# Alternate-job DMA transposes of the attention probabilities with two source and two destination buffers, and later value products for those jobs

A Trainium2 kernel in raw Bass, reviewed for correctness before it was run.

## The reference

~~~python
import numpy as np
import jax
import jax.numpy as jnp
def _softmax(x, axis=-1):
    return jax.nn.softmax(x, axis=axis)
def _gelu(x):
    return jax.nn.gelu(x, approximate=True)
def _silu(x):
    return jax.nn.silu(x)
def _sigmoid(x):
    return jax.nn.sigmoid(x)
def _layernorm(x, axis=-1, eps=1e-05):
    m = jnp.mean(x, axis=axis, keepdims=True)
    v = jnp.var(x, axis=axis, keepdims=True)
    return (x - m) / jnp.sqrt(v + eps)
def _scatter_add(tgt, idx, src, axis=0):
    return tgt.at[idx].add(src)
def _segment_sum(src, seg, n):
    return jax.ops.segment_sum(src, seg, n)
kernel_name = 'mk_xattn_ffn_d1_seqx_r2_16bc8c'
def setup_inputs(seed: int=0):
    np.random.seed(seed)
    _w = jnp.asarray
    def _rec_inputs():
        import jax
        import jax.numpy as jnp
        _rk = jax.random.key(seed)
        x = -0.0003929 + 0.9999 * jax.random.normal(jax.random.fold_in(_rk, 1), (4, 1024, 1024), jnp.float32)
        _lenS = 1024 - jax.random.randint(jax.random.fold_in(_rk, 7), (4,), 0, max(1, 1024 // 4) + 1, jnp.int32)
        _lenS2 = 1024 - jax.random.randint(jax.random.fold_in(_rk, 8), (4,), 0, max(1, 1024 // 4) + 1, jnp.int32)
        _ctx_2048P = jax.random.normal(jax.random.fold_in(_rk, 11), (4, 16, 1024), jnp.float32)
        _ctx_2048c = jax.random.dirichlet(jax.random.fold_in(_rk, 511), 0.3 * jnp.ones((16,), jnp.float32), (4, 1024))
        _ctx_2048t = jnp.einsum('bsk,bkd->bsd', _ctx_2048c, _ctx_2048P)
        _ctx_2048t = _ctx_2048t * jax.lax.rsqrt(jnp.mean(jnp.square(_ctx_2048t)) + 1e-12) * 0.953939
        ctx_2048 = 2.81802e-05 + 1.00001 * (_ctx_2048t + 0.3 * jax.random.normal(jax.random.fold_in(_rk, 611), (4, 1024, 1024), jnp.float32))
        return (x, ctx_2048)
    x, ctx_2048 = _rec_inputs()
    def _L0_xattn_setup():
        import jax, jax.numpy as jnp
        import numpy as np
        HIDDEN = 1024
        NUM_HEADS = 16
        HEAD_DIM = HIDDEN // NUM_HEADS
        CHUNK = 512
        SCALE = HEAD_DIM ** (-0.5)
        def _chunked_causal_attention(q, k, v):
            B, H, S, D = q.shape
            n_chunks = S // CHUNK
            kc = k.reshape(B, H, n_chunks, CHUNK, D).transpose(2, 0, 1, 3, 4)
            vc = v.reshape(B, H, n_chunks, CHUNK, D).transpose(2, 0, 1, 3, 4)
            j0s = jnp.arange(n_chunks) * CHUNK
            q_idx = jnp.arange(S)[:, None]
            k_off = jnp.arange(CHUNK)[None, :]
            out0 = jnp.zeros_like(q)
            m0 = jnp.full((B, H, S, 1), -jnp.inf, dtype=q.dtype)
            s0 = jnp.zeros((B, H, S, 1), dtype=q.dtype)
            def step(carry, inputs):
                out, m, s = carry
                kj, vj, j0 = inputs
                scores = jnp.einsum('bhqd,bhkd->bhqk', q, kj) * SCALE
                causal = j0 + k_off > q_idx
                scores = jnp.where(causal[None, None], -jnp.inf, scores)
                chunk_max = scores.max(axis=-1, keepdims=True)
                new_m = jnp.maximum(m, chunk_max)
                exp_old = jnp.exp(m - new_m)
                exp_c = jnp.exp(scores - new_m)
                new_s = s * exp_old + exp_c.sum(axis=-1, keepdims=True)
                out = out * (s / new_s) * exp_old + jnp.einsum('bhqk,bhkd->bhqd', exp_c / new_s, vj)
                return ((out, new_m, new_s), None)
            (out, _, _), _ = jax.lax.scan(step, (out0, m0, s0), (kc, vc, j0s))
            return out
        key = jax.random.key(seed)
        kq, kk, kv = jax.random.split(key, 3)
        B, S = (2, 2048)
        return {'query': jax.random.normal(kq, (B, S, HIDDEN), dtype=jnp.float32), 'key': jax.random.normal(kk, (B, S, HIDDEN), dtype=jnp.float32), 'value': jax.random.normal(kv, (B, S, HIDDEN), dtype=jnp.float32)}
    _L0_xattn_all = _L0_xattn_setup()
    _L0_xattn_in = {k: v for k, v in _L0_xattn_all.items() if k in ()}
    del _L0_xattn_all
    def _L0_ffn_setup():
        import jax, jax.numpy as jnp
        import numpy as np
        NBITS = 4
        OUT_F = 1024
        IN_F = 1024
        def _bit_ste(w, nbits):
            step = float(2 ** nbits - 1)
            w = jnp.clip(w, -1.0, 1.0)
            return jnp.round(jnp.abs(w) * step) / step * jnp.sign(w)
        key = jax.random.key(seed)
        ks = jax.random.split(key, 6)
        ex = np.arange(NBITS - 1, -1, -1)
        exps = jnp.asarray(2.0 ** ex / (2.0 ** NBITS - 1), dtype=jnp.float32)
        inp = {'input': jax.random.normal(ks[0], (8, 1024, IN_F), dtype=jnp.float32), 'pweight': jax.random.normal(ks[1], (OUT_F, IN_F, NBITS), dtype=jnp.float32), 'nweight': jax.random.normal(ks[2], (OUT_F, IN_F, NBITS), dtype=jnp.float32), 'exps': exps, 'bexps': exps, 'mask_weight': jnp.ones((NBITS,), dtype=jnp.float32), 'scale': jnp.array([0.05], dtype=jnp.float32), 'pbias': jax.random.uniform(ks[3], (OUT_F, NBITS), dtype=jnp.float32, minval=0.0, maxval=float(2 ** NBITS - 1)) // 1.0 % 2.0, 'nbias': jax.random.uniform(ks[4], (OUT_F, NBITS), dtype=jnp.float32, minval=0.0, maxval=float(2 ** NBITS - 1)) // 1.0 % 2.0, 'biasscale': jnp.array([0.05], dtype=jnp.float32)}
        return inp
    _L0_ffn_all = _L0_ffn_setup()
    _L0_ffn_in = {k: v for k, v in _L0_ffn_all.items() if k in ('pweight', 'nweight', 'exps', 'bexps', 'mask_weight', 'scale', 'pbias', 'nbias', 'biasscale')}
    del _L0_ffn_all
    return {'x': x, 'ctx_2048': ctx_2048, 'L0_ffn_pweight': _L0_ffn_in['pweight'], 'L0_ffn_nweight': _L0_ffn_in['nweight'], 'L0_ffn_exps': _L0_ffn_in['exps'], 'L0_ffn_bexps': _L0_ffn_in['bexps'], 'L0_ffn_mask_weight': _L0_ffn_in['mask_weight'], 'L0_ffn_scale': _L0_ffn_in['scale'], 'L0_ffn_pbias': _L0_ffn_in['pbias'], 'L0_ffn_nbias': _L0_ffn_in['nbias'], 'L0_ffn_biasscale': _L0_ffn_in['biasscale']}
def reference(x, ctx_2048, L0_ffn_pweight, L0_ffn_nweight, L0_ffn_exps, L0_ffn_bexps, L0_ffn_mask_weight, L0_ffn_scale, L0_ffn_pbias, L0_ffn_nbias, L0_ffn_biasscale):
    import jax
    import jax.numpy as jnp
    def _L0_xattn_ref(query, key, value):
        import jax, jax.numpy as jnp
        import numpy as np
        HIDDEN = 1024
        NUM_HEADS = 16
        HEAD_DIM = HIDDEN // NUM_HEADS
        CHUNK = 512
        SCALE = HEAD_DIM ** (-0.5)
        def _chunked_causal_attention(q, k, v):
            B, H, S, D = q.shape
            n_chunks = S // CHUNK
            kc = k.reshape(B, H, n_chunks, CHUNK, D).transpose(2, 0, 1, 3, 4)
            vc = v.reshape(B, H, n_chunks, CHUNK, D).transpose(2, 0, 1, 3, 4)
            j0s = jnp.arange(n_chunks) * CHUNK
            q_idx = jnp.arange(S)[:, None]
            k_off = jnp.arange(CHUNK)[None, :]
            out0 = jnp.zeros_like(q)
            m0 = jnp.full((B, H, S, 1), -jnp.inf, dtype=q.dtype)
            s0 = jnp.zeros((B, H, S, 1), dtype=q.dtype)
            def step(carry, inputs):
                out, m, s = carry
                kj, vj, j0 = inputs
                scores = jnp.einsum('bhqd,bhkd->bhqk', q, kj) * SCALE
                causal = j0 + k_off > q_idx
                scores = jnp.where(causal[None, None], -jnp.inf, scores)
                chunk_max = scores.max(axis=-1, keepdims=True)
                new_m = jnp.maximum(m, chunk_max)
                exp_old = jnp.exp(m - new_m)
                exp_c = jnp.exp(scores - new_m)
                new_s = s * exp_old + exp_c.sum(axis=-1, keepdims=True)
                out = out * (s / new_s) * exp_old + jnp.einsum('bhqk,bhkd->bhqd', exp_c / new_s, vj)
                return ((out, new_m, new_s), None)
            (out, _, _), _ = jax.lax.scan(step, (out0, m0, s0), (kc, vc, j0s))
            return out
        B, S, _ = query.shape
        q = query.reshape(B, S, NUM_HEADS, HEAD_DIM).transpose(0, 2, 1, 3)
        k = key.reshape(B, S, NUM_HEADS, HEAD_DIM).transpose(0, 2, 1, 3)
        v = value.reshape(B, S, NUM_HEADS, HEAD_DIM).transpose(0, 2, 1, 3)
        out = _chunked_causal_attention(q, k, v)
        return out.transpose(0, 2, 1, 3).reshape(B, S, HIDDEN)
    def _L0_ffn_ref(input, pweight, nweight, exps, bexps, mask_weight, scale, pbias, nbias, biasscale):
        import jax, jax.numpy as jnp
        import numpy as np
        NBITS = 4
        OUT_F = 1024
        IN_F = 1024
        def _bit_ste(w, nbits):
            step = float(2 ** nbits - 1)
            w = jnp.clip(w, -1.0, 1.0)
            return jnp.round(jnp.abs(w) * step) / step * jnp.sign(w)
        temp = 1.0
        mask = jax.nn.sigmoid(mask_weight)
        soft = jax.nn.sigmoid(temp * pweight) - jax.nn.sigmoid(temp * nweight)
        weight = jnp.einsum('oin,n->oi', soft, exps * mask) * scale[0]
        bias_raw = jnp.einsum('on,n->o', pbias - nbias, bexps)
        bias = _bit_ste(bias_raw, NBITS) * biasscale[0]
        return jnp.einsum('bsi,oi->bso', input, weight) + bias
    x = x + _L0_xattn_ref(_layernorm(x, axis=-1), ctx_2048, ctx_2048)
    x = x + _L0_ffn_ref(_layernorm(x, axis=-1), L0_ffn_pweight, L0_ffn_nweight, L0_ffn_exps, L0_ffn_bexps, L0_ffn_mask_weight, L0_ffn_scale, L0_ffn_pbias, L0_ffn_nbias, L0_ffn_biasscale)
    return x
_drawn_inputs = setup_inputs
def setup_inputs(seed=0):
    import zlib
    import numpy as np
    out = dict(_drawn_inputs(seed))
    spreads = {'L0_ffn_mask_weight': (1.0, 0.6)}
    factors = {'L0_ffn_bexps': 4.447, 'L0_ffn_pbias': 4.604, 'L0_ffn_nbias': 4.522}
    for name, (base, spread) in spreads.items():
        noise = np.random.default_rng([zlib.crc32(name.encode()), seed]).standard_normal(out[name].shape)
        drawn = base * np.exp(spread * noise) if base else spread * noise
        out[name] = jnp.asarray(drawn.astype(out[name].dtype))
    for name, factor in factors.items():
        out[name] = (out[name] * factor).astype(out[name].dtype)
    return out
~~~

## The kernel before

This version passed the check below.

Parts that the change does not touch are left out, as marked.

~~~python
import math
from contextlib import ExitStack
import concourse.bass as bass
from concourse import mybir
ALU = mybir.AluOpType
ACT = mybir.ActivationFunctionType
AX_X = mybir.AxisListType.X
F32 = mybir.dt.float32
F16 = mybir.dt.float16
BF16 = mybir.dt.bfloat16
P = 128
B, SEQ, DM = 4, 1024, 1024
NT = SEQ // P
TILES = B * NT
RING = 7
H, D = 16, 64
KT_N = DM // P
NBITS = 4
EPS = 1e-5
SCALE = D ** -0.5
P_SCALE = 1024.0
MASKED = -1e30
ROUND = 1.5 * 2 ** 23
GROUP = 4
GROUPS = H // GROUP
HPJ = [4, 4, 2, 2, 1, 1, 1, 1]
HEAD_STRIDE = [128, 256, 512, 512, 1024, 1024, 1024, 1024]
V_PLACES, K_PLACES = 10, 9
WCH = 256
CHUNKS = 32
UNITS = CHUNKS // 2
PAIRS = 6
class Job:
    def __init__(self, n, t, q, chunk0, turned):
        self.n, self.t, self.q = n, t, q
        self.i = t % NT
        self.heads = HPJ[self.i]
        self.head0 = q * self.heads
        self.keys = (self.i + 1) * P
        self.par = n % 2
        self.blocks = blocks = self.heads * (self.i + 1)
        self.d = turned if self.heads < 3 and t > 3 and q > 0 and q % 3 == 0 else None
        count = -(-blocks // 4) if self.d is None else 0
        size = -(-blocks // count) if count else 0
        self.chunks = [(chunk0 + c, range(size * c, min(size * c + size, blocks))) for c in range(count)]
        self.group = GROUPS * t + self.head0 // GROUP
        self.opens_group = self.head0 % GROUP == 0
        self.closes_group = (self.head0 + self.heads) % GROUP == 0
JOBS, FIRST = [], []
for _t in range(TILES):
    FIRST.append(len(JOBS))
    for _q in range(H // HPJ[_t % NT]):
        JOBS.append(Job(len(JOBS), _t, _q, sum(len(j.chunks) for j in JOBS), sum(j.d is not None for j in JOBS)))
FIRST.append(len(JOBS))
TURNED = [j for j in JOBS if j.d is not None]
LAST_OF_GROUP = [j.n for j in JOBS if j.closes_group]
def steps(t):
    return FIRST[t + 1] - FIRST[t]
def batch_end(t):
    return FIRST[(t // NT + 1) * NT]
def linear_plan(t):
    if t == 3:
        return [(0, 4, 4)]
    if t == 4:
        return [(1, 2, 14)]
    return [(t - 3, 0, steps(t))] if 4 < t < TILES else []
def y_plan(t):
    if t < 3 or t >= TILES:
        return []
    if t == 3:
        return [0, 1]
    return [t - 2] + ([t - 1] if t == TILES - 1 else [])
TAIL = TILES - 3
MATMULS = 2 * 3 * KT_N
def matmuls_at(t, s):
    out = []
    for k, s0, n in linear_plan(t):
        if s0 <= s < s0 + n:
            out.append((k, MATMULS * (s - s0) // n, MATMULS * (s - s0 + 1) // n))
    return out
Y_HI, Y_LO = {4: 0, 8: 0, 16: 0}, {4: 1, 8: 2, 16: 2}
C_HI, C_LO = {4: 1, 8: 2, 16: 4}, {4: 2, 8: 4, 16: 6}
Q_STEPS = {4: (0, 1, 2, 3), 8: (1, 2, 4, 6), 16: (3, 5, 8, 11)}
LOADS = {4: (2, 2), 8: (4, 4), 16: (9, 9)}
SWAP = {4: (0, 2), 8: (2, 6), 16: (6, 14)}
BIAS_JOBS = (4, 5)
BIAS = {4: 2, 8: 4, 16: 9}
Y_LATE = {1: (6, 7, 7), TILES - 2: (12, 13, 14)}
# ... lines 89 to 93 left out
def late_in(t):
    return [k for k in y_plan(t) if k in Y_LATE]
def y_at(t, s, part):
    return [k for k in y_plan(t)
            if s == (Y_LATE[k][part] if k in Y_LATE else (Y_HI, Y_LO)[part - 1][steps(t)])]
def turn_k_step(t):
    return 12 if steps(t) == 16 and t % NT < NT - 1 else steps(t) - 1
def low_on_pool(t):
    return t > 3 and steps(t) > 4
def by_dma(t):
    return (t + 1) // 2
def reached(eng, s, value):
    if value > 0:
        eng.wait_ge(s, value)
def build(nc, x, ctx_in, weights_in, exps, bexps, mask_weight, scale, pbias, nbias, biasscale, out):
    x_t = x.rearrange("b (i p) d -> (b i) p d", p=P)
    c_t = ctx_in.rearrange("b (i p) d -> (b i) p d", p=P)
    out_t = out.rearrange("b (i p) d -> (b i) p d", p=P)
    with ExitStack() as stack:
        def sb(name, shape, dt):
            return stack.enter_context(nc.sbuf_tensor(name, shape, dt))
        def sem(name):
            return stack.enter_context(nc.semaphore(name))
        wt = sb("wt", [P, 2, KT_N, DM], F16)
        v16 = sb("v16", [P, V_PLACES, H, 2 * D], F16)
        kt16 = sb("kt16", [P, K_PLACES, H, P], F16)
        ring = sb("ring", [P, RING, DM], F32)
        pd = sb("pd", [P, 2, 2 * 8 * P], F16)
        cin = sb("cin", [P, DM], F32)
        norm32 = sb("norm32", [P, DM], F32)
        q16 = sb("q16", [P, H, 2 * D], F16)
        qt = sb("qt", [P, 2, H, P], F16)
        qs = sb("qs", [P, H, P], F16)
        p32 = sb("p32", [P, 2, 8 * P], F32)
        pt = sb("pt", [P, 2, 2 * 8, P], F16)
        att = sb("att", [P, 2, GROUP, D], F32)
        y16 = sb("y16", [P, 2, KT_N, P], F16)
        yt = sb("yt", [P, 2, 2 * KT_N, P], F16)
        bias_row = sb("bias_row", [P, DM], F32)
        id32 = sb("id32", [P, P], F32)
        id16 = sb("id16", [P, P], F16)
        idb = sb("idb", [P, P], BF16)
        maskb = sb("maskb", [P, P], BF16)
        half_neg = sb("half_neg", [P, 1], F32)
        mx = sb("mx", [P, 2, GROUP], F32)
        rowsum = sb("rowsum", [P, 2, H], F32)
        rinv = sb("rinv", [P, 2, GROUP], F32)
        stats = sb("stats", [P, 2, 12], F32)
        mv = sb("mv", [P, 2, 2], F32)
        rstd = sb("rstd", [P, 2, 3], F32)
        small = sb("small", [P, 18], F32)
        bvec = sb("bvec", [P, 8], F32)
        p16 = pd[:, 0]
        ptd = pd[:, 1].rearrange("p (k c) -> p k c", c=P)
        def chunk_place(places):
            return places.bitcast(F32).rearrange("p (a n k) -> p a n k", a=2, n=NBITS)
        pairs = [chunk_place(v16[:, 8:10].rearrange("p a h c -> p (a h c)")),
                 chunk_place(kt16[:, 7:9].rearrange("p a h c -> p (a h c)")),
                 chunk_place(kt16[:, 5:7].rearrange("p a h c -> p (a h c)")),
                 chunk_place(v16[:, 6:8].rearrange("p a h c -> p (a h c)")),
                 chunk_place(pd[:, :, :].rearrange("p a c -> p (a c)")),
                 chunk_place(yt[:, :, :, :].rearrange("p a k c -> p (a k c)"))]
        coef_diag = ring[:, 6, 0:NBITS * P].rearrange("p (n q) -> p n q", n=NBITS)
        swapped = v16[:, 2]
        ones32 = y16[:, 0, 0:2, :].bitcast(F32).rearrange("p a b -> p (a b)")
        bits = y16[:, 1, 0, :].bitcast(F32).rearrange("p (a n) -> p a n", a=2)
        bdiag = kt16[:, 4].rearrange("p h c -> p (h c)").bitcast(F32).rearrange("p (j q) -> p j q", j=8)
        coef = small[:, 14:18]
        def weight_cols(part, u):
            half, k = divmod(u, KT_N)
            return wt[:, part, k, 2 * WCH * half:2 * WCH * (half + 1)]
        slot = stack.enter_context(nc.psum_tensor("slot", [P, 2, 1024], F32))
        ptb = stack.enter_context(nc.psum_tensor("ptb", [P, 2, 512], F32))
        obank = stack.enter_context(nc.psum_tensor("obank", [P, 4, P], F32))
        ffnb = stack.enter_context(nc.psum_tensor("ffnb", [P, 512], F32))
        oacc = obank[:, 0:2, :].rearrange("p a b -> p (a b)").rearrange("p (h d) -> p h d", d=D)
        first_kt = slot[:, 0, :].bitcast(F16).rearrange("p (h c) -> p h c", c=P)
        first_qt = slot[:, 1, :].bitcast(F16).rearrange("p (h c) -> p h c", c=P)
        first_qs = ptb[:, :, :].rearrange("p a b -> p (a b)").bitcast(F16).rearrange("p (h c) -> p h c", c=P)
        x_in = [sem(f"x_in{r}") for r in range(4)]
        c_in = sem("c_in")
        q_in = [sem(f"q_in{r}") for r in range(2)]
        qs_in = [sem(f"qs_in{r}") for r in range(2)]
        k_in = [sem(f"k_in{r}") for r in range(2)]
        y_in = [sem(f"y_in{r}") for r in range(2)]
        w_in = [sem(f"w_in{r}") for r in range(PAIRS)]
        out_done = [sem(f"out_done{r}") for r in range(4)]
        small_in = sem("small_in")
        s_done, mx_ready, p_done = sem("s_done"), sem("mx_ready"), sem("p_done")
        t_done, hi_done, lo_done, pv_done = sem("t_done"), sem("hi_done"), sem("lo_done"), sem("pv_done")
        p16_hi, p16_lo, pt_in = sem("p16_hi"), sem("p16_lo"), sem("pt_in")
        osb_done = sem("osb_done")
        rinv_ready, x1_ready = sem("rinv_ready"), sem("x1_ready")
        q_stats, q_mv, q_rs, q_norm, q_hi, q_lo = (sem("q_" + n) for n in ("stats", "mv", "rs", "norm", "hi", "lo"))
        y_stats, y_mv, y_rs, y_norm, y_hi, y_lo = (sem("y_" + n) for n in ("stats", "mv", "rs", "norm", "hi", "lo"))
        c_hi, c_lo = sem("c_hi"), sem("c_lo")
        bias_added, ffn_done, res_done = sem("bias_added"), sem("ffn_done"), sem("res_done")
        th_ready, d_ready, w_sub, w_summed, w_hi, w_lo = (
            sem("w_" + n) for n in ("tanh", "diff", "sub", "summed", "hi", "lo"))
        pool_const, coef_tanh, coef_step, bias_step = (
            sem(n) for n in ("pool_const", "coef_tanh", "coef_step", "bias_step"))
        bias_summed, bias_out = sem("bias_summed"), sem("bias_out")
        q_swapped, first_turned, first_out = sem("q_swapped"), sem("first_turned"), sem("first_out")
        block = stack.enter_context(nc.Block())
        @block.sync
        def _(sp):
            def load_x(t):
                if t >= RING:
                    sp.wait_ge(out_done[(t - RING) % 4], 16 * ((t - RING) // 4 + 1))
                elif t >= 6:
                    sp.wait_ge(w_lo, UNITS)
                sp.dma_start(ring[:, t % RING, :], x_t[t]).then_inc(x_in[t % 4], 16)
            def load_c(t):
                reached(sp, c_lo, t)
                sp.dma_start(cin[:, :], c_t[t]).then_inc(c_in, 16)
            def load_w(w):
                reached(sp, w_summed, w - PAIRS + 1)
                sp.dma_start(pairs[w % PAIRS], weights_in[w]).then_inc(w_in[w % PAIRS], 16)
            def turn_k(t):
                sp.wait_ge(c_lo, t + 1)
                if t >= K_PLACES:
                    sp.wait_ge(s_done, batch_end(t - K_PLACES))
                elif t >= 5:
                    sp.wait_ge(w_lo, UNITS)
                sp.dma_start_transpose(kt16[:, t % K_PLACES], v16[:, t % V_PLACES]).then_inc(k_in[t % 2], 16)
            def turn_q(t):
                sp.wait_ge(q_lo, t + 1)
                if t >= 2:
                    sp.wait_ge(s_done, FIRST[t - 1])
                sp.dma_start_transpose(qt[:, t % 2], q16[:, :, :]).then_inc(q_in[t % 2], 16)
            def turn_p(j):
                sp.wait_ge(p16_lo, j.d + 1)
                if j.d > 0:
                    sp.wait_ge(pv_done, TURNED[j.d - 1].n + 1)
                sp.dma_start_transpose(ptd[:, 0:2 * j.blocks], p16[:, 0:2 * P * j.blocks]).then_inc(pt_in, 16)
            def swap_q(t, half):
                heads = slice(H // 2 * half, H // 2 * (half + 1))
                sp.wait_ge(q_in[t % 2], 16 * by_dma(t))
                if t > 0:
                    sp.wait_ge(s_done, FIRST[t - 1] + steps(t - 1) // 2 * (half + 1))
                sp.dma_start(qs[0:D, heads], qt[D:P, t % 2, heads]).then_inc(qs_in[half], 16)
                sp.dma_start(qs[D:P, heads], qt[0:D, t % 2, heads]).then_inc(qs_in[half], 16)
            def turn_y(k):
                sp.wait_ge(y_lo, k + 1)
                if k < 2:
                    sp.wait_ge(w_summed, CHUNKS)
                else:
                    sp.wait_ge(ffn_done, 2 * (k - 2) + 2)
                sp.dma_start_transpose(yt[:, k % 2], y16[:, :, :, :].rearrange("p a k c -> p (a k) c")
                                       ).then_inc(y_in[k % 2], 16)
            def store(k):
                sp.wait_ge(res_done, 2 * k + 2)
                sp.dma_start(out_t[k], ring[:, k % RING, :]).then_inc(out_done[k % 4], 16)
            load_x(0)
            load_c(0)
# ... lines 249 to 293 left out
            for r in range(4):
                sp.wait_ge(out_done[r], 16 * TILES // 4)
        @block.tensor
        def _(pe):
            def scores(j):
# ... lines 299 to 302 left out
                elif t > 0 and j.q in (0, steps(t) // 2):
                    pe.wait_ge(qs_in[0 if j.q == 0 else 1], 32 * t)
                if t > 0 and j.q == 0:
                    pe.wait_ge(k_in[t % 2], 16 * by_dma(t))
                place0 = t - i
                for hh in range(j.heads):
                    h, base = j.head0 + hh, hh * HEAD_STRIDE[i]
                    first = 0
                    while first <= i:
# ... lines 312 to 318 left out
                        first = end
                    last = pe.matmul(slot[:, j.par, base + i * P:base + (i + 1) * P], idb[:, :], maskb[:, :],
                                     start=False, stop=True, skip_group_check=True)
                last.then_inc(s_done, 1)
            def transpose_p(j):
                if j.d is None:
                    pe.wait_ge(p_done, j.n + 1)
                for c, blocks in j.chunks:
                    reached(pe, lo_done, c - 1)
                    for at, k in enumerate(blocks):
                        last = pe.transpose(ptb[:, c % 2, at * P:(at + 1) * P], p32[:, j.par, k * P:(k + 1) * P],
                                            id32[:, :])
                    last.then_inc(t_done, 1)
            def values(j):
                if j.opens_group:
                    reached(pe, osb_done, j.group)
                if j.n + 1 in BIAS_JOBS:
                    pe.wait_ge(bias_out, j.n + 2 - BIAS_JOBS[0])
                if j.d is None:
                    pe.wait_ge(lo_done, j.chunks[-1][0] + 1)
                else:
                    pe.wait_ge(pt_in, 16 * (j.d + 1))
                turned = pt[:, j.par] if j.d is None else ptd
                for hh in range(j.heads):
                    h = j.head0 + hh
                    for blk in range(j.i + 1):
                        k = hh * (j.i + 1) + blk
                        v = v16[:, (j.t - j.i + blk) % V_PLACES, h]
                        dst = oacc[:, h % GROUP, :]
                        pe.matmul(dst, turned[:, k, :], v[:, 0:D], start=blk == 0, stop=False, skip_group_check=True)
                        pe.matmul(dst, turned[:, k, :], v[:, D:2 * D], start=False, stop=False,
                                  skip_group_check=True)
                        last = pe.matmul(dst, turned[:, j.blocks + k, :], v[:, 0:D], start=False, stop=blk == j.i,
                                         skip_group_check=True)
                last.then_inc(pv_done, 1)
            def linear(k, m0, m1, spare=None):
                for m in range(m0, m1):
                    half, r = divmod(m, 3 * KT_N)
                    term, kk = divmod(r, KT_N)
                    a, c = ((0, 0), (1, 0), (0, 1))[term]
                    if m == 0:
                        pe.wait_ge(y_in[k % 2], 16 * (k // 2 + 1))
                        if k == 0:
                            pe.wait_ge(w_lo, UNITS)
                    dst = ffnb[:, :] if spare is None or half == 0 else spare
                    if r == 0 and (spare is None or k > TAIL or half == 0):
                        reached(pe, res_done, 2 * k + half - (k > TAIL))
                    last = pe.matmul(dst, yt[:, k % 2, a * KT_N + kk, :], wt[:, c, kk, half * 512:half * 512 + 512],
                                     start=r == 0, stop=r == 3 * KT_N - 1)
                    if r == 3 * KT_N - 1:
                        last.then_inc(ffn_done, 1)
            def bias_part(r):
                pe.wait_ge(bias_step, 18)
                pe.wait_ge(osb_done, JOBS[BIAS_JOBS[r] - 2].group + 1)
                for k in range(4):
                    last = pe.matmul(obank[:, k, :], ones32[:, :], bdiag[:, 4 * r + k, :], start=True, stop=True)
                last.then_inc(bias_summed, 1)
            def weights(u):
# ... lines 377 to 379 left out
                for w in (2 * u, 2 * u + 1):
                    if w % 2:
                        pe.wait_ge(d_ready, u + 1)
                    else:
                        pe.wait_ge(w_sub, u + 1)
                    diff = pairs[w % PAIRS][:, 0]
# ... lines 386 to 394 left out
            pe.wait_ge(pool_const, 11)
            pe.wait_ge(c_lo, 1)
            first_transposes(first_kt, v16[:, 0])
            pe.wait_ge(q_lo, 1)
            first_transposes(first_qt, q16)
            pe.wait_ge(q_swapped, 2)
            first_transposes(first_qs, swapped)
            scores(JOBS[0])
            scores(JOBS[1])
            for j in JOBS:
                if j.n + 2 < len(JOBS):
                    scores(JOBS[j.n + 2])
                if j.n > 1:
                    values(JOBS[j.n - 2])
                transpose_p(j)
                if j.n < UNITS:
                    weights(j.n)
                if j.n in BIAS_JOBS:
                    bias_part(j.n - BIAS_JOBS[0])
                for k, m0, m1 in matmuls_at(j.t, j.q):
                    linear(k, m0, m1)
            values(JOBS[-2])
            values(JOBS[-1])
            pe.wait_ge(p_done, len(JOBS))
            for k in range(TAIL, TILES):
                linear(k, 0, MATMULS, slot[:, 0, 0:512])
        @block.scalar
        def _(act):
            def exponentials(j):
                act.wait_ge(mx_ready, j.n + 1)
                if j.n > 1 and JOBS[j.n - 2].d is not None:
                    act.wait_ge(p16_lo, JOBS[j.n - 2].d + 1)
                for hh in range(j.heads):
                    base = hh * HEAD_STRIDE[j.i]
                    last = nc.scalar.activation(
                        p32[:, j.par, hh * j.keys:(hh + 1) * j.keys], slot[:, j.par, base:base + j.keys],
                        ACT.Exp, bias=mx[:, j.par, hh:hh + 1], scale=1.0,
                        accum_out=rowsum[:, j.t % 2, j.head0 + hh:j.head0 + hh + 1])
                last.then_inc(p_done, 1)
                if j.d is not None:
                    act.wait_ge(p_done, j.n + 1)
                    reached(act, pt_in, 16 * j.d)
                    size = P * j.blocks
                    nc.scalar.activation(p16[:, 0:size], p32[:, j.par, 0:size], ACT.Copy, scale=P_SCALE
                                         ).then_inc(p16_hi, 1)
            def high_parts(j):
                reached(act, pv_done, j.n - 1)
                for c, blocks in j.chunks:
                    act.wait_ge(t_done, c + 1)
                    nc.scalar.activation(pt[:, j.par, blocks.start:blocks.stop, :],
                                         ptb[:, c % 2, 0:P * len(blocks)].rearrange("p (k c) -> p k c", c=P),
                                         ACT.Copy, scale=P_SCALE).then_inc(hi_done, 1)
            def q_split(t):
                act.wait_ge(q_norm, t + 1)
                if t == 1:
                    act.wait_ge(first_turned, 2)
                elif t > 1:
                    act.wait_ge(q_in[(t - 1) % 2], 16 * by_dma(t - 1))
                nc.scalar.copy(q16[:, :, 0:D], norm32[:, :].rearrange("p (h d) -> p h d", d=D)).then_inc(q_hi, 1)
            def c_split(t):
                act.wait_ge(c_in, 16 * (t + 1))
                if t >= V_PLACES:
                    act.wait_ge(pv_done, batch_end(t - V_PLACES))
                elif t >= 6:
                    act.wait_ge(w_lo, UNITS)
                nc.scalar.copy(v16[:, t % V_PLACES, :, 0:D], cin[:, :].rearrange("p (h d) -> p h d", d=D)
                               ).then_inc(c_hi, 1)
            def y_split(k):
                act.wait_ge(y_norm, k + 1)
                if k > 0:
                    act.wait_ge(y_in[(k - 1) % 2], 16 * ((k - 1) // 2 + 1))
                nc.scalar.copy(y16[:, 0, :, :], norm32[:, :].rearrange("p (k c) -> p k c", c=P)).then_inc(y_hi, 1)
            def bias_part(r):
                act.wait_ge(bias_summed, r + 1)
                nc.scalar.copy(bias_row[:, :].rearrange("p (q j) -> p j q", j=8)[:, 4 * r:4 * r + 4, :],
                               obank[:, :, :]).then_inc(bias_out, 1)
            def weights_high(u):
                act.wait_ge(w_summed, 2 * u + 2)
                nc.scalar.copy(weight_cols(0, u), ffnb[:, :]).then_inc(w_hi, 1)
            def chunk_tanh(w):
                act.wait_ge(w_in[w % PAIRS], 16 * (w // PAIRS + 1))
                place = pairs[w % PAIRS]
                nc.scalar.activation(place, place, ACT.Tanh, scale=0.5).then_inc(th_ready, 1)
            for at, src in ((0, exps), (4, bexps), (8, mask_weight), (12, scale), (13, biasscale)):
                n = src.shape[0]
# ... lines 480 to 484 left out
            q_split(0)
            act.wait_ge(first_turned, 1)
            nc.scalar.copy(kt16[:, 0], first_kt).then_inc(first_out, 1)
            act.wait_ge(first_turned, 3)
            nc.scalar.copy(qs[:, :, :], first_qs).then_inc(first_out, 1)
            act.wait_ge(small_in, 16 * 7)
            nc.scalar.activation(coef, small[:, 8:12], ACT.Tanh, scale=0.5).then_inc(coef_tanh, 1)
            chunk_tanh(0)
            c_split(1)
# ... lines 494 to 497 left out
            for j in JOBS:
# ... lines 499 to 510 left out
                for k in y_at(t, s, 1):
                    y_split(k)
                if s == C_HI[steps(t)] and t + 2 < TILES:
                    c_split(t + 2)
                if q_at(t, s, 2):
                    q_split(t + 2)
            for k in range(TILES - 1, TILES):
                y_split(k)
        @block.vector
        def _(dve):
            def maxima(j):
                dve.wait_ge(s_done, j.n + 1)
                src = slot[:, j.par, :].rearrange("p (h c) -> p h c", c=HEAD_STRIDE[j.i])
                nc.vector.tensor_reduce(mx[:, j.par, 0:j.heads], src[:, 0:j.heads, 0:j.keys], AX_X, ALU.max,
                                        negate=True).then_inc(mx_ready, 1)
            def low_parts(j):
                for c, blocks in j.chunks:
                    dve.wait_ge(hi_done, c + 1)
                    nc.vector.scalar_tensor_tensor(
                        pt[:, j.par, j.blocks + blocks.start:j.blocks + blocks.stop, :],
                        ptb[:, c % 2, 0:P * len(blocks)].rearrange("p (k c) -> p k c", c=P), P_SCALE,
                        pt[:, j.par, blocks.start:blocks.stop, :], ALU.mult, ALU.subtract).then_inc(lo_done, 1)
            def low_part_unturned(j):
                dve.wait_ge(p16_hi, j.d + 1)
                size = P * j.blocks
                nc.vector.scalar_tensor_tensor(p16[:, size:2 * size], p32[:, j.par, 0:size], P_SCALE,
                                               p16[:, 0:size], ALU.mult, ALU.subtract).then_inc(p16_lo, 1)
            def output(g):
                dve.wait_ge(p_done, LAST_OF_GROUP[g] + 1)
                h0 = GROUP * (g % GROUPS)
                nc.vector.reciprocal(rinv[:, g % 2, :], rowsum[:, g // GROUPS % 2, h0:h0 + GROUP]
                                     ).then_inc(rinv_ready, 1)
                dve.wait_ge(rinv_ready, g + 1)
                dve.wait_ge(pv_done, LAST_OF_GROUP[g] + 1)
                reached(dve, x1_ready, g - 1)
                nc.vector.scalar_tensor_tensor(att[:, g % 2], oacc, 1.0 / P_SCALE,
                                               rinv[:, g % 2, :].unsqueeze(2).to_broadcast([P, GROUP, D]),
                                               ALU.mult, ALU.mult).then_inc(osb_done, 1)
            def moments(k, t, src, s_stats, s_mv, s_rs):
                reached(dve, s_rs, 3 * t)
                for half in range(2):
                    nc.vector.bn_stats(stats[:, k, 6 * half:6 * half + 6], src[:, 512 * half:512 * half + 512]
                                       ).then_inc(s_stats, 1)
                dve.wait_ge(s_stats, 2 * t + 2)
                nc.vector.bn_aggr(mv[:, k, :], stats[:, k, :]).then_inc(s_mv, 1)
            def q_moments(t):
                dve.wait_ge(x_in[t % 4], 16 * (t // 4 + 1))
# ... lines 558 to 561 left out
            def q_split(t):
                dve.wait_ge(q_hi, t + 1)
                nc.vector.tensor_tensor(q16[:, :, D:2 * D], norm32[:, :].rearrange("p (h d) -> p h d", d=D),
                                        q16[:, :, 0:D], ALU.subtract).then_inc(q_lo, 1)
            def c_split(t):
                dve.wait_ge(c_hi, t + 1)
                v = v16[:, t % V_PLACES]
                nc.vector.tensor_tensor(v[:, :, D:2 * D], cin[:, :].rearrange("p (h d) -> p h d", d=D),
                                        v[:, :, 0:D], ALU.subtract).then_inc(c_lo, 1)
            def y_split(k):
                dve.wait_ge(y_hi, k + 1)
                nc.vector.tensor_tensor(y16[:, 1, :, :], norm32[:, :].rearrange("p (k c) -> p k c", c=P),
                                        y16[:, 0, :, :], ALU.subtract).then_inc(y_lo, 1)
            def result(k, half, spare=None):
                if half == 0:
                    dve.wait_ge(bias_added, k + 1)
                dve.wait_ge(ffn_done, 2 * k + half + 1)
                cols = ring[:, k % RING, 512 * half:512 * half + 512]
                src = ffnb[:, :] if spare is None or half == 0 else spare
                nc.vector.tensor_tensor(cols, src, cols, ALU.add).then_inc(res_done, 1)
            def first_difference(u):
                dve.wait_ge(th_ready, 2 * u + 1)
                place = pairs[2 * u % PAIRS]
                nc.vector.tensor_tensor(place[:, 0], place[:, 0], place[:, 1], ALU.subtract).then_inc(w_sub, 1)
            def weights_low(u):
                dve.wait_ge(w_hi, u + 1)
# ... lines 588 to 615 left out
            dve.wait_ge(q_hi, 1)
            nc.vector.tensor_copy(swapped[:, :, D:2 * D], q16[:, :, 0:D]).then_inc(q_swapped, 1)
            q_split(0)
            dve.wait_ge(q_lo, 1)
            nc.vector.tensor_copy(swapped[:, :, 0:D], q16[:, :, D:2 * D]).then_inc(q_swapped, 1)
            dve.wait_ge(first_turned, 2)
            nc.vector.tensor_copy(qt[:, 0], first_qt).then_inc(first_out, 1)
            q_moments(1)
            dve.wait_ge(coef_tanh, 1)
            bias_link(nc.vector.tensor_scalar(coef, coef, 0.5, 0.5, ALU.mult, ALU.add))
            bias_link(nc.vector.tensor_tensor(coef, coef, small[:, 0:4], ALU.mult))
            bias_link(nc.vector.tensor_scalar(coef, coef, small[:, 12:13], 0.5, ALU.mult, ALU.mult))
            dve.wait_ge(pool_const, 11)
            for n in range(NBITS):
                nc.vector.tensor_scalar(coef_diag[:, n, :], id32[:, :], coef[:, n:n + 1], None, ALU.mult
                                        ).then_inc(coef_step, 1)
            c_split(1)
            q_split(1)
            maxima(JOBS[0])
            maxima(JOBS[1])
            first_difference(0)
            for j in JOBS:
                t, s = j.t, j.q
                if 0 <= j.n - 1 < UNITS:
                    weights_low(j.n - 1)
                if j.n + 2 < len(JOBS):
                    maxima(JOBS[j.n + 2])
                if j.n + 1 < len(JOBS) and JOBS[j.n + 1].d is not None:
                    low_part_unturned(JOBS[j.n + 1])
                if j.n > 1 and JOBS[j.n - 2].closes_group:
                    output(JOBS[j.n - 2].group)
                low_parts(j)
                if j.n + 1 < UNITS:
                    first_difference(j.n + 1)
                if j.n == 1:
                    bias_vector()
                if j.n == 2:
                    bias_diagonals()
                if not low_on_pool(t):
                    for k in y_at(t, s, 2):
                        y_split(k)
                    if s == C_LO[steps(t)] and t + 2 < TILES:
                        c_split(t + 2)
                if q_at(t, s, 0):
                    q_moments(t + 2)
                if not low_on_pool(t) and q_at(t, s, 3):
                    q_split(t + 2)
                for k, m0, m1 in matmuls_at(t, s):
                    for half in range(2):
                        if m0 < MATMULS // 2 * (half + 1) <= m1:
                            result(k, half)
                for k in y_begun(t, s):
                    y_moments(k)
            output(GROUPS * TILES - 1)
            spare = slot[:, 0, 0:512]
            for k in range(TAIL, TILES):
                if TILES - 2 < k + 2 < TILES:
                    y_moments(k + 2)
                    y_split(k + 2)
                result(k, 0, spare)
                result(k, 1, spare)
        @block.gpsimd
        def _(pool):
            def deviation(k, t, s_mv, s_rs, factor):
                pool.wait_ge(s_mv, t + 1)
                nc.gpsimd.tensor_scalar(rstd[:, k, 0:1], mv[:, k, 1:2], EPS, factor, ALU.add, ALU.mult
                                        ).then_inc(s_rs, 1)
                pool.wait_ge(s_rs, 3 * t + 1)
                nc.gpsimd.tensor_tensor(rstd[:, k, 1:2], rstd[:, k, 0:1], half_neg[:, :], ALU.pow).then_inc(s_rs, 1)
                pool.wait_ge(s_rs, 3 * t + 2)
                nc.gpsimd.tensor_scalar(rstd[:, k, 2:3], mv[:, k, 0:1], rstd[:, k, 1:2], -1.0, ALU.mult, ALU.mult
                                        ).then_inc(s_rs, 1)
                pool.wait_ge(s_rs, 3 * t + 3)
            def normalise(k, src, done):
                nc.gpsimd.tensor_scalar(norm32[:, :], src, rstd[:, k, 1:2], rstd[:, k, 2:3], ALU.mult, ALU.add
                                        ).then_inc(done, 1)
            def q_prepare(t, y_before):
                deviation(0, t, q_mv, q_rs, 1.0 / SCALE ** 2)
                reached(pool, q_lo, t)
                reached(pool, y_lo, y_before)
                normalise(0, ring[:, t % RING, :], q_norm)
# ... lines 697 to 701 left out
            def q_split(t):
                pool.wait_ge(q_hi, t + 1)
                nc.gpsimd.tensor_tensor(q16[:, :, D:2 * D], norm32[:, :].rearrange("p (h d) -> p h d", d=D),
                                        q16[:, :, 0:D], ALU.subtract).then_inc(q_lo, 1)
            def c_split(t):
                pool.wait_ge(c_hi, t + 1)
                v = v16[:, t % V_PLACES]
                nc.gpsimd.tensor_tensor(v[:, :, D:2 * D], cin[:, :].rearrange("p (h d) -> p h d", d=D),
                                        v[:, :, 0:D], ALU.subtract).then_inc(c_lo, 1)
            def y_split(k):
                pool.wait_ge(y_hi, k + 1)
                nc.gpsimd.tensor_tensor(y16[:, 1, :, :], norm32[:, :].rearrange("p (k c) -> p k c", c=P),
                                        y16[:, 0, :, :], ALU.subtract).then_inc(y_lo, 1)
            def add_bias(k):
                pool.wait_ge(y_norm, k + 1)
# ... lines 717 to 726 left out
            def difference(w):
                pool.wait_ge(th_ready, w + 1)
                place = pairs[w % PAIRS]
                nc.gpsimd.tensor_tensor(place[:, 0], place[:, 0], place[:, 1], ALU.subtract).then_inc(d_ready, 1)
            nc.gpsimd.memset(id32[:, :], 0.0).then_inc(pool_const, 1)
            nc.gpsimd.memset(idb[:, :], 0.0).then_inc(pool_const, 1)
# ... lines 733 to 776 left out
_INS = ['L0_ffn_exps', 'L0_ffn_bexps', 'L0_ffn_mask_weight', 'L0_ffn_scale', 'L0_ffn_pbias', 'L0_ffn_nbias',
        'L0_ffn_biasscale']
def kernel(**inputs):
# ... lines 780 to 784 left out
    def give(name, a):
        a = _np.ascontiguousarray(a)
        arrays[f"in_{name}_dram"] = a
        args.append(nc.dram_tensor(f"in_{name}_dram", a.shape, mybir.dt.from_np(a.dtype), kind="ExternalInput").ap())
# ... lines 789 to 795 left out
    args.append(nc.dram_tensor("out_0_dram", (B, SEQ, DM), F32, kind="ExternalOutput").ap())
# ... lines 797 to 800 left out
~~~

## The change

The change sends the odd jobs with few heads, from tile 4 on and in two-head tiles from q = 3 on, through the DMA transpose instead of the TensorE transpose, so more of the probability transposes leave TensorE. The fp16 split gets two source planes and the transposed result two places, the second being `pt[:, 1]`, with one completion semaphore per place, so that two transposes can be under way. TensorE runs the value products of a DMA-turned job at the end of its trip and VectorE normalises the group there too, which gives the DMA more time. `used_before` computes which earlier value product must have finished before a destination may be overwritten.

~~~diff
--- before.py
+++ after.py
@@ -38,9 +38,9 @@
         self.head0 = q * self.heads
         self.keys = (self.i + 1) * P
         self.par = n % 2
         self.blocks = blocks = self.heads * (self.i + 1)
-        self.d = turned if self.heads < 3 and t > 3 and q > 0 and q % 3 == 0 else None
+        self.d = turned if self.heads < 3 and t > 3 and q % 2 and q >= self.heads * 2 - 1 else None
         count = -(-blocks // 4) if self.d is None else 0
         size = -(-blocks // count) if count else 0
         self.chunks = [(chunk0 + c, range(size * c, min(size * c + size, blocks))) for c in range(count)]
         self.group = GROUPS * t + self.head0 // GROUP
@@ -52,8 +52,11 @@
     for _q in range(H // HPJ[_t % NT]):
         JOBS.append(Job(len(JOBS), _t, _q, sum(len(j.chunks) for j in JOBS), sum(j.d is not None for j in JOBS)))
 FIRST.append(len(JOBS))
 TURNED = [j for j in JOBS if j.d is not None]
+def used_before(j):
+    earlier = [k.n for k in JOBS[:j.n] if (k.d % 2 == j.d % 2 if k.d is not None else j.d % 2 and k.par)]
+    return earlier[-1] + 1 if earlier else 0
 LAST_OF_GROUP = [j.n for j in JOBS if j.closes_group]
 def steps(t):
     return FIRST[t + 1] - FIRST[t]
 def batch_end(t):
@@ -117,9 +120,9 @@
         wt = sb("wt", [P, 2, KT_N, DM], F16)
         v16 = sb("v16", [P, V_PLACES, H, 2 * D], F16)
         kt16 = sb("kt16", [P, K_PLACES, H, P], F16)
         ring = sb("ring", [P, RING, DM], F32)
-        pd = sb("pd", [P, 2, 2 * 8 * P], F16)
+        pd = sb("pd", [P, 3, 2 * 8 * P], F16)
         cin = sb("cin", [P, DM], F32)
         norm32 = sb("norm32", [P, DM], F32)
         q16 = sb("q16", [P, H, 2 * D], F16)
         qt = sb("qt", [P, 2, H, P], F16)
@@ -142,17 +145,17 @@
         mv = sb("mv", [P, 2, 2], F32)
         rstd = sb("rstd", [P, 2, 3], F32)
         small = sb("small", [P, 18], F32)
         bvec = sb("bvec", [P, 8], F32)
-        p16 = pd[:, 0]
-        ptd = pd[:, 1].rearrange("p (k c) -> p k c", c=P)
+        p16 = [pd[:, 0], pd[:, 1]]
+        ptd = [pd[:, 2].rearrange("p (k c) -> p k c", c=P), pt[:, 1]]
         def chunk_place(places):
             return places.bitcast(F32).rearrange("p (a n k) -> p a n k", a=2, n=NBITS)
         pairs = [chunk_place(v16[:, 8:10].rearrange("p a h c -> p (a h c)")),
                  chunk_place(kt16[:, 7:9].rearrange("p a h c -> p (a h c)")),
                  chunk_place(kt16[:, 5:7].rearrange("p a h c -> p (a h c)")),
                  chunk_place(v16[:, 6:8].rearrange("p a h c -> p (a h c)")),
-                 chunk_place(pd[:, :, :].rearrange("p a c -> p (a c)")),
+                 chunk_place(pd[:, 0:2, :].rearrange("p a c -> p (a c)")),
                  chunk_place(yt[:, :, :, :].rearrange("p a k c -> p (a k c)"))]
         coef_diag = ring[:, 6, 0:NBITS * P].rearrange("p (n q) -> p n q", n=NBITS)
         swapped = v16[:, 2]
         ones32 = y16[:, 0, 0:2, :].bitcast(F32).rearrange("p a b -> p (a b)")
@@ -180,9 +183,10 @@
         out_done = [sem(f"out_done{r}") for r in range(4)]
         small_in = sem("small_in")
         s_done, mx_ready, p_done = sem("s_done"), sem("mx_ready"), sem("p_done")
         t_done, hi_done, lo_done, pv_done = sem("t_done"), sem("hi_done"), sem("lo_done"), sem("pv_done")
-        p16_hi, p16_lo, pt_in = sem("p16_hi"), sem("p16_lo"), sem("pt_in")
+        p16_hi, p16_lo = sem("p16_hi"), sem("p16_lo")
+        pt_in = [sem(f"pt_in{r}") for r in range(2)]
         osb_done = sem("osb_done")
         rinv_ready, x1_ready = sem("rinv_ready"), sem("x1_ready")
         q_stats, q_mv, q_rs, q_norm, q_hi, q_lo = (sem("q_" + n) for n in ("stats", "mv", "rs", "norm", "hi", "lo"))
         y_stats, y_mv, y_rs, y_norm, y_hi, y_lo = (sem("y_" + n) for n in ("stats", "mv", "rs", "norm", "hi", "lo"))
@@ -222,11 +226,11 @@
                     sp.wait_ge(s_done, FIRST[t - 1])
                 sp.dma_start_transpose(qt[:, t % 2], q16[:, :, :]).then_inc(q_in[t % 2], 16)
             def turn_p(j):
                 sp.wait_ge(p16_lo, j.d + 1)
-                if j.d > 0:
-                    sp.wait_ge(pv_done, TURNED[j.d - 1].n + 1)
-                sp.dma_start_transpose(ptd[:, 0:2 * j.blocks], p16[:, 0:2 * P * j.blocks]).then_inc(pt_in, 16)
+                reached(sp, pv_done, used_before(j))
+                sp.dma_start_transpose(ptd[j.d % 2][:, 0:2 * j.blocks], p16[j.d % 2][:, 0:2 * P * j.blocks]
+                                       ).then_inc(pt_in[j.d % 2], 16)
             def swap_q(t, half):
                 heads = slice(H // 2 * half, H // 2 * (half + 1))
                 sp.wait_ge(q_in[t % 2], 16 * by_dma(t))
                 if t > 0:
@@ -336,10 +340,10 @@
                     pe.wait_ge(bias_out, j.n + 2 - BIAS_JOBS[0])
                 if j.d is None:
                     pe.wait_ge(lo_done, j.chunks[-1][0] + 1)
                 else:
-                    pe.wait_ge(pt_in, 16 * (j.d + 1))
-                turned = pt[:, j.par] if j.d is None else ptd
+                    pe.wait_ge(pt_in[j.d % 2], 16 * (j.d // 2 + 1))
+                turned = pt[:, j.par] if j.d is None else ptd[j.d % 2]
                 for hh in range(j.heads):
                     h = j.head0 + hh
                     for blk in range(j.i + 1):
                         k = hh * (j.i + 1) + blk
@@ -403,17 +407,19 @@
             scores(JOBS[1])
             for j in JOBS:
                 if j.n + 2 < len(JOBS):
                     scores(JOBS[j.n + 2])
-                if j.n > 1:
+                if j.n > 1 and JOBS[j.n - 2].d is None:
                     values(JOBS[j.n - 2])
                 transpose_p(j)
                 if j.n < UNITS:
                     weights(j.n)
                 if j.n in BIAS_JOBS:
                     bias_part(j.n - BIAS_JOBS[0])
                 for k, m0, m1 in matmuls_at(j.t, j.q):
                     linear(k, m0, m1)
+                if j.n > 1 and JOBS[j.n - 2].d is not None:
+                    values(JOBS[j.n - 2])
             values(JOBS[-2])
             values(JOBS[-1])
             pe.wait_ge(p_done, len(JOBS))
             for k in range(TAIL, TILES):
@@ -432,11 +438,11 @@
                         accum_out=rowsum[:, j.t % 2, j.head0 + hh:j.head0 + hh + 1])
                 last.then_inc(p_done, 1)
                 if j.d is not None:
                     act.wait_ge(p_done, j.n + 1)
-                    reached(act, pt_in, 16 * j.d)
+                    reached(act, pt_in[j.d % 2], 16 * (j.d // 2))
                     size = P * j.blocks
-                    nc.scalar.activation(p16[:, 0:size], p32[:, j.par, 0:size], ACT.Copy, scale=P_SCALE
+                    nc.scalar.activation(p16[j.d % 2][:, 0:size], p32[:, j.par, 0:size], ACT.Copy, scale=P_SCALE
                                          ).then_inc(p16_hi, 1)
             def high_parts(j):
                 reached(act, pv_done, j.n - 1)
                 for c, blocks in j.chunks:
@@ -532,10 +538,11 @@
                         pt[:, j.par, blocks.start:blocks.stop, :], ALU.mult, ALU.subtract).then_inc(lo_done, 1)
             def low_part_unturned(j):
                 dve.wait_ge(p16_hi, j.d + 1)
                 size = P * j.blocks
-                nc.vector.scalar_tensor_tensor(p16[:, size:2 * size], p32[:, j.par, 0:size], P_SCALE,
-                                               p16[:, 0:size], ALU.mult, ALU.subtract).then_inc(p16_lo, 1)
+                split = p16[j.d % 2]
+                nc.vector.scalar_tensor_tensor(split[:, size:2 * size], p32[:, j.par, 0:size], P_SCALE,
+                                               split[:, 0:size], ALU.mult, ALU.subtract).then_inc(p16_lo, 1)
             def output(g):
                 dve.wait_ge(p_done, LAST_OF_GROUP[g] + 1)
                 h0 = GROUP * (g % GROUPS)
                 nc.vector.reciprocal(rinv[:, g % 2, :], rowsum[:, g // GROUPS % 2, h0:h0 + GROUP]
@@ -641,10 +648,11 @@
                 if j.n + 2 < len(JOBS):
                     maxima(JOBS[j.n + 2])
                 if j.n + 1 < len(JOBS) and JOBS[j.n + 1].d is not None:
                     low_part_unturned(JOBS[j.n + 1])
-                if j.n > 1 and JOBS[j.n - 2].closes_group:
-                    output(JOBS[j.n - 2].group)
+                ended = JOBS[j.n - 2] if j.n > 1 and JOBS[j.n - 2].closes_group else None
+                if ended is not None and ended.d is None:
+                    output(ended.group)
                 low_parts(j)
                 if j.n + 1 < UNITS:
                     first_difference(j.n + 1)
                 if j.n == 1:
@@ -665,8 +673,10 @@
                         if m0 < MATMULS // 2 * (half + 1) <= m1:
                             result(k, half)
                 for k in y_begun(t, s):
                     y_moments(k)
+                if ended is not None and ended.d is not None:
+                    output(ended.group)
             output(GROUPS * TILES - 1)
             spare = slot[:, 0, 0:512]
             for k in range(TAIL, TILES):
                 if TILES - 2 < k + 2 < TILES:
~~~

## The check

The check is the build for the chip, then a run in the instruction-level simulator with its race detector on. The run must end, and the outputs must be finite and agree with the reference within bounds. The ways it can end:

A. it passes
B. a data race: two accesses to the same memory (SBUF, PSUM or DRAM) that nothing orders, a PSUM bank conflict among them
C. a semaphore race: a wait that different increments can meet, or an increment or clear that is not ordered with a wait and can change what the wait sees
D. deadlock or hang: instructions wait on each other for ever, whether the build finds the cycle, the simulator stops, or the run times out
E. NaN or inf turns up in an output or on the way
F. wrong values: finite, but they differ from the reference by more than the check allows
G. a read of memory that was never written or still holds another tile's data, or an access out of bounds
H. the build refuses the kernel: no space, an operand or instruction that the hardware rules do not allow, or a check of the builder such as low-precision accumulation
I. the chip stops the program with an error

## The review, before the run

**Which jobs are turned.** Every tile has an even number of jobs, so `par` equals `q % 2` and all turned jobs have par 1. One-head tiles turn q = 1, 3, …, 15. Two-head tiles from t = 10 turn q = 3, 5, 7. That is 32 in tiles 4–7 and 38 in each later batch.

**Destinations.**
- `ptd[0]` is `pd[:, 2]`, used only by even d. `used_before` gives job d-2, so the overwrite waits for its last reader.
- `ptd[1]` is `pt[:, 1]`, shared with unturned par-1 jobs. For odd d, `else j.d % 2 and k.par` includes those jobs. d = 1 (n = 27) waits for job 23, the last odd job of tile 3. d = 35 at (t=11, q=3) waits for (11,1).
- In the other direction, `reached(act, pv_done, j.n - 1)` covers every par-1 job up to n-2. VectorE's low half follows through `hi_done`.
- `pv_done` still rises in job order: each trip runs exactly `values(n-2)`, early or late.

**Sources.** `p16[d % 2]` is rewritten only after `reached(act, pt_in[j.d % 2], 16 * (j.d // 2))`, which is exactly the DMA of d-2. The planes alias `pairs[4]`. ScalarE has already waited for all 32 `w_summed` in `weights_high` by then. `pd[:, 2]` lies outside that alias.

**Semaphore counts.** TensorE waits for `16 * (j.d // 2 + 1)`. DMA d+2 cannot start before ScalarE has seen DMA d complete and TensorE has finished `values` of d. No two DMAs in flight share a `pt_in`, the hazard the Trainium skill describes on its DMA page.

**p32.** Exponentials of job n still wait for `p16_lo` of a turned n-2. For an unturned n-2, ScalarE has waited on `t_done`.

**Deadlock, the main risk.** `values(n-2)` now follows `linear`, and `output` ends the VectorE trip.
- Unturned j after turned j-2 occurs at q = 1 of tiles 8, 16, 24 and 11, 19, 27. There `high_parts(j)` waits for products issued after `linear`. At (8,1) `linear` covers matmuls 12–24, at (11,1) 6–12. Neither has m = 0 or r = 0, so neither waits. `transpose_p(j)` needs only the preceding job's chunks.
- The half boundary falls on an even trip except in tile 4, at s = 9. It needs `result(1, 0)` from VectorE trip (4,8), which does not need the late products of trip 9.
- Group openers that follow a turned closer are even jobs, so their `osb_done` comes from the previous VectorE trip's end.
- At (8,1) VectorE runs `y_split(6)` and `result(5, 0)` before `output(31)`. Both need GpSimd work that the step tables place no later than (8,0): `Y_HI` is 0 and `BIAS[16]` is 9.
- At (11,3) `turn_p` waits for products in TensorE trip (11,3). The scores there are for q = 5, which wait for no DMA.

**Least trusted place.** The sync and GpSimd loop bodies are not shown. A GpSimd residual add placed ahead of `y_prepare(6)` would close a cycle at (8,1). The `y_plan(t + 1)`-style bounds, `Y_LATE` and `turn_k_step` suggest the safe order.

**Space.** `pd` grows by 4096 bytes. The declared tensors total about 212,660 bytes per partition. The SBUF page of the Trainium skill gives about 208 KiB usable, which is 212,992. It fits narrowly, and reusing `pt[:, 1]` instead of a fourth plane fits a tight budget.

**Safe by inspection.** Turned blocks are at most 8, so 2·8·128 columns fill one plane. The DMA writes all `2 * j.blocks` blocks that `values` reads. PSUM use is unchanged; the `oacc` guards `osb_done` and `pv_done` remain. The visible DMA transposes are all issued from SP. Numerics use the same hi/lo split and `P_SCALE`. In the tail, job (31,13) ends the last trip and the final two `values` follow in order.

Chances: A 82%, B 4%, C 1%, D 6%, E 0.5%, F 1%, G 0.5%, H 4.5%, I 0.5%.

Forecast: A

## The result

The version passed the check. It also gave the right result on a Trainium2 chip.

## An earlier try

An earlier version of this change failed with a semaphore race:

~~~text
SemaphoreRace: PE (I-2605) waits for semaphore $133 pt_in >= 16, which can be met by SP (I-195) (incremented it to 16) and also by SP (I-200) (incremented it to 32): on hardware the wait may pass after either.
~~~

From that version to this one:

~~~diff
--- before.py
+++ after.py
@@ -178,19 +178,20 @@
         q_in = [sem(f"q_in{r}") for r in range(2)]
         qs_in = [sem(f"qs_in{r}") for r in range(2)]
         k_in = [sem(f"k_in{r}") for r in range(2)]
         y_in = [sem(f"y_in{r}") for r in range(2)]
         w_in = [sem(f"w_in{r}") for r in range(PAIRS)]
         out_done = [sem(f"out_done{r}") for r in range(4)]
         small_in = sem("small_in")
         s_done, mx_ready, p_done = sem("s_done"), sem("mx_ready"), sem("p_done")
         t_done, hi_done, lo_done, pv_done = sem("t_done"), sem("hi_done"), sem("lo_done"), sem("pv_done")
-        p16_hi, p16_lo, pt_in = sem("p16_hi"), sem("p16_lo"), sem("pt_in")
+        p16_hi, p16_lo = sem("p16_hi"), sem("p16_lo")
+        pt_in = [sem(f"pt_in{r}") for r in range(2)]
         osb_done = sem("osb_done")
         rinv_ready, x1_ready = sem("rinv_ready"), sem("x1_ready")
         q_stats, q_mv, q_rs, q_norm, q_hi, q_lo = (sem("q_" + n) for n in ("stats", "mv", "rs", "norm", "hi", "lo"))
         y_stats, y_mv, y_rs, y_norm, y_hi, y_lo = (sem("y_" + n) for n in ("stats", "mv", "rs", "norm", "hi", "lo"))
         c_hi, c_lo = sem("c_hi"), sem("c_lo")
         bias_added, ffn_done, res_done = sem("bias_added"), sem("ffn_done"), sem("res_done")
         th_ready, d_ready, w_sub, w_summed, w_hi, w_lo = (
             sem("w_" + n) for n in ("tanh", "diff", "sub", "summed", "hi", "lo"))
         pool_const, coef_tanh, coef_step, bias_step = (
@@ -222,19 +223,19 @@
             def turn_q(t):
                 sp.wait_ge(q_lo, t + 1)
                 if t >= 2:
                     sp.wait_ge(s_done, FIRST[t - 1])
                 sp.dma_start_transpose(qt[:, t % 2], q16[:, :, :]).then_inc(q_in[t % 2], 16)
             def turn_p(j):
                 sp.wait_ge(p16_lo, j.d + 1)
                 reached(sp, pv_done, used_before(j))
                 sp.dma_start_transpose(ptd[j.d % 2][:, 0:2 * j.blocks], p16[j.d % 2][:, 0:2 * P * j.blocks]
-                                       ).then_inc(pt_in, 16)
+                                       ).then_inc(pt_in[j.d % 2], 16)
             def swap_q(t, half):
                 heads = slice(H // 2 * half, H // 2 * (half + 1))
                 sp.wait_ge(q_in[t % 2], 16 * by_dma(t))
                 if t > 0:
                     sp.wait_ge(s_done, FIRST[t - 1] + steps(t - 1) // 2 * (half + 1))
                 sp.dma_start(qs[0:D, heads], qt[D:P, t % 2, heads]).then_inc(qs_in[half], 16)
                 sp.dma_start(qs[D:P, heads], qt[0:D, t % 2, heads]).then_inc(qs_in[half], 16)
             def turn_y(k):
                 sp.wait_ge(y_lo, k + 1)
@@ -334,19 +335,19 @@
                     last.then_inc(t_done, 1)
             def values(j):
                 if j.opens_group:
                     reached(pe, osb_done, j.group)
                 if j.n + 1 in BIAS_JOBS:
                     pe.wait_ge(bias_out, j.n + 2 - BIAS_JOBS[0])
                 if j.d is None:
                     pe.wait_ge(lo_done, j.chunks[-1][0] + 1)
                 else:
-                    pe.wait_ge(pt_in, 16 * (j.d + 1))
+                    pe.wait_ge(pt_in[j.d % 2], 16 * (j.d // 2 + 1))
                 turned = pt[:, j.par] if j.d is None else ptd[j.d % 2]
                 for hh in range(j.heads):
                     h = j.head0 + hh
                     for blk in range(j.i + 1):
                         k = hh * (j.i + 1) + blk
                         v = v16[:, (j.t - j.i + blk) % V_PLACES, h]
                         dst = oacc[:, h % GROUP, :]
                         pe.matmul(dst, turned[:, k, :], v[:, 0:D], start=blk == 0, stop=False, skip_group_check=True)
                         pe.matmul(dst, turned[:, k, :], v[:, D:2 * D], start=False, stop=False,
@@ -432,19 +433,19 @@
                 for hh in range(j.heads):
                     base = hh * HEAD_STRIDE[j.i]
                     last = nc.scalar.activation(
                         p32[:, j.par, hh * j.keys:(hh + 1) * j.keys], slot[:, j.par, base:base + j.keys],
                         ACT.Exp, bias=mx[:, j.par, hh:hh + 1], scale=1.0,
                         accum_out=rowsum[:, j.t % 2, j.head0 + hh:j.head0 + hh + 1])
                 last.then_inc(p_done, 1)
                 if j.d is not None:
                     act.wait_ge(p_done, j.n + 1)
-                    reached(act, pt_in, 16 * (j.d - 1))
+                    reached(act, pt_in[j.d % 2], 16 * (j.d // 2))
                     size = P * j.blocks
                     nc.scalar.activation(p16[j.d % 2][:, 0:size], p32[:, j.par, 0:size], ACT.Copy, scale=P_SCALE
                                          ).then_inc(p16_hi, 1)
             def high_parts(j):
                 reached(act, pv_done, j.n - 1)
                 for c, blocks in j.chunks:
                     act.wait_ge(t_done, c + 1)
                     nc.scalar.activation(pt[:, j.par, blocks.start:blocks.stop, :],
                                          ptb[:, c % 2, 0:P * len(blocks)].rearrange("p (k c) -> p k c", c=P),
~~~

## Which parts matter

Each of these was run through the same check:

- the change without its part at lines 154 to 228 (from `chunk_place(pd[:, :, :].rearrange("p a c -> p (a c)")),`) of the kernel before: was refused by the build ("AssertionError: in_.size() = 262144, out.size() = 393216 in_.shape = (128, 2, 4, 256), out.shape = (128, 2, 4, 384) /   line 806, in kernel: build(nc, *args) /   line 201, in build: @block.sync")

## Why

The riskiest place is the completion semaphore of the probability transposes, and the earlier try decides it. That version already had two source planes and two destinations, but one `pt_in`. The tool refused it: PE waits for "semaphore $133 pt_in >= 16, which can be met by SP (I-195) (incremented it to 16) and also by SP (I-200) (incremented it to 32)". On TensorE only d = 0 waits for 16, since that wait was `16 * (j.d + 1)`.

The first two turned jobs show why. Tile 4 begins at n = 24, so d = 0 is n = 25 and d = 1 is n = 27. `used_before` gives 0 for d = 0. For d = 1 it gives 24, from job 23, the last odd unturned job. So DMA 1 waits for `p16_lo` ≥ 2 and `pv_done` ≥ 24, and neither needs `values` of job 25. Both DMAs may be in flight. The kernel before was safe with one semaphore because every transpose after the first waited for `pv_done` of `TURNED[j.d - 1].n + 1`, and ScalarE waited for `pt_in` at `16 * j.d` before it rewrote the one source plane; the second destination removed the first chain, and the second source plane, with the wait at `16 * (j.d - 1)`, removed the other.

The final version gives each place its own `pt_in[j.d % 2]`. DMA d+2 is the next one on that semaphore. Its `p16_lo` wait stands behind ScalarE's `reached(act, pt_in[j.d % 2], 16 * (j.d // 2))`, which for d+2 means that DMA d has completed. That same wait protects the source plane from being overwritten under the DMA. TensorE's wait for `16 * (j.d // 2 + 1)` therefore has one possible cause.

`ptd[1]` is `pt[:, 1]`, shared with unturned odd jobs. `reached(sp, pv_done, used_before(j))` orders a DMA after the last reader. The term `else j.d % 2 and k.par` matters at d = 35, (11,3), where the last reader is the unturned (11,1). Without the term the wait would go back to d = 33, at (10,5), and the DMA could overwrite probabilities still to be read (not run). The other way, `reached(act, pv_done, j.n - 1)` covers every earlier odd job.

The planes alias `pairs[4]`. `exponentials` of job 25 needs `mx_ready` ≥ 26, from VectorE trip 23. Trip 16 had run `weights_low(15)`, which waits for `w_hi` ≥ 16 and so for `w_summed` ≥ 32. The slice `pd[:, 0:2, :]` keeps the place at 2048 fp32 columns; the run without its part of the change was refused with out.shape (128, 2, 4, 384).

Late `values` could have closed a cycle where an unturned job follows a turned one by two. At (11,1), TensorE order is `transpose_p`, `linear`, `values` of (10,7). ScalarE's `high_parts` of (11,1) waits for those products, so `lo_done` of that job comes after them. `transpose_p` is safe because a job has at most 8 blocks, hence at most two chunks, and chunk c waits for no chunk later than c-2. A third chunk would wait for its own job's first and hang (not run). `linear` there covers matmuls 6 to 11, with no wait inside.

The runs do not test the `used_before` term, the late `values` or the late `output` separately. The GpSimd and sync trip bodies are mostly left out, so their order is settled only by the passing run.

## On a chip

The version also gave the right result on a Trainium2 chip, but a simulator pass alone does not show what overlapping DMAs do on silicon: the page "DMA: Bandwidth & Descriptors" of the Trainium skill says that up to 16 engines finish a DMA independently, and that transposes in flight from two different streams can silently corrupt each other. In the code shown all DMA transposes are issued from `sp`, so they form one stream; the left-out lines are not covered by this.

## The review in hindsight

The forecast of A was right. The deciding step was "No two DMAs in flight share a `pt_in`", backed by the chain from DMA d through ScalarE and TensorE to DMA d+2. That is exactly the point on which the earlier try failed.

Two steps were stated more briefly than they deserve. "`transpose_p(j)` needs only the preceding job's chunks" rests on no job having more than 8 blocks and so more than two chunks, and the review did not count them there; at (8,1) the last chunk waited for belongs to (7,14), so what holds is that no chunk of the job itself is needed. "ScalarE has already waited for all 32 `w_summed` in `weights_high` by then" relied on a call site that is left out, although the chain `mx_ready`, `weights_low`, `w_hi` proves it from printed lines. Neither changes the conclusion.

The space count of 212,660 bytes matches the declared tensors, and the build accepted it. The largest share of the remaining doubt, 6 of 18 points, went to deadlock, where the order on GpSimd could not be read.

## What to carry to other kernels

When a DMA destination goes from one buffer to two, look for the wait that used to keep consecutive DMAs apart: a shared completion semaphore may have been safe only through that wait. Where a wait is for one of several DMAs that can be in flight, give each slot its own semaphore, recount the thresholds per slot, and check that the next DMA on that semaphore is issued only after the previous one on it was seen complete. When a buffer that others view or alias grows, recheck every such view; here the alias of `pd` over its whole length was refused by the build.
